# The q/k transposes' evacuation and the score matmuls: one fp32 copy in place of an fp16 high/low pair

A Trainium2 kernel in raw Bass, reviewed for correctness before it was run.

## The reference

~~~python
import numpy as np
import jax
import jax.numpy as jnp
def _softmax(x, axis=-1):
    return jax.nn.softmax(x, axis=axis)
def _gelu(x):
    return jax.nn.gelu(x, approximate=True)
def _silu(x):
    return jax.nn.silu(x)
def _sigmoid(x):
    return jax.nn.sigmoid(x)
def _layernorm(x, axis=-1, eps=1e-05):
    m = jnp.mean(x, axis=axis, keepdims=True)
    v = jnp.var(x, axis=axis, keepdims=True)
    return (x - m) / jnp.sqrt(v + eps)
def _scatter_add(tgt, idx, src, axis=0):
    return tgt.at[idx].add(src)
def _segment_sum(src, seg, n):
    return jax.ops.segment_sum(src, seg, n)
kernel_name = 'mk_decoder_preln_d1_seqx_r4_97a3f2'
def setup_inputs(seed: int=0):
    np.random.seed(seed)
    _w = jnp.asarray
    def _rec_inputs():
        import jax
        import jax.numpy as jnp
        _rk = jax.random.key(seed)
        x = 7.22e-05 + 1 * jax.random.normal(jax.random.fold_in(_rk, 1), (32, 112, 256), jnp.float32)
        _lenS = 112 - jax.random.randint(jax.random.fold_in(_rk, 7), (32,), 0, max(1, 112 // 4) + 1, jnp.int32)
        _lenS2 = 375 - jax.random.randint(jax.random.fold_in(_rk, 8), (32,), 0, max(1, 375 // 4) + 1, jnp.int32)
        _ctx_1024P = jax.random.normal(jax.random.fold_in(_rk, 11), (32, 16, 256), jnp.float32)
        _ctx_1024c = jax.random.dirichlet(jax.random.fold_in(_rk, 511), 0.3 * jnp.ones((16,), jnp.float32), (32, 375))
        _ctx_1024t = jnp.einsum('bsk,bkd->bsd', _ctx_1024c, _ctx_1024P)
        _ctx_1024t = _ctx_1024t * jax.lax.rsqrt(jnp.mean(jnp.square(_ctx_1024t)) + 1e-12) * 0.953939
        ctx_1024 = -4.77421e-07 + 0.031248 * (_ctx_1024t + 0.3 * jax.random.normal(jax.random.fold_in(_rk, 611), (32, 375, 256), jnp.float32))
        return (x, ctx_1024)
    x, ctx_1024 = _rec_inputs()
    def _L0_attn_setup():
        import jax, jax.numpy as jnp
        import numpy as np
        NORM_EPS = 1e-06
        QK_SCALE = 1.0 / 128.0
        ROTARY_BASE = 2500
        INFTY_APPROX = 1e+30
        B, T, M, H, D = (2, 512, 256, 8, 128)
        def _rmsnorm(x, eps=NORM_EPS):
            ms = jnp.mean(jnp.square(x), axis=-1, keepdims=True)
            return x / jnp.sqrt(ms + eps)
        def _rope(x, base=ROTARY_BASE):
            length, width = (x.shape[-2], x.shape[-1])
            half = width // 2
            pos = jnp.arange(length, dtype=x.dtype)[:, None]
            freqs = jnp.power(jnp.asarray(base, x.dtype), -jnp.arange(half, dtype=x.dtype) / half)[None, :]
            rad = pos * freqs
            cos = jnp.cos(rad)[None, None]
            sin = jnp.sin(rad)[None, None]
            even, odd = jnp.split(x, 2, axis=-1)
            return jnp.concatenate([even * cos - odd * sin, even * sin + odd * cos], axis=-1)
        key = jax.random.key(seed)
        ks = jax.random.split(key, 5)
        std = M ** (-0.5)
        return {'x': jax.random.normal(ks[0], (B, T, M), jnp.float32), 'wq': jax.random.normal(ks[1], (M, H, D), jnp.float32) * std, 'wk': jax.random.normal(ks[2], (M, H, D), jnp.float32) * std, 'wv': jax.random.normal(ks[3], (M, H, D), jnp.float32) * std, 'wo': jax.random.normal(ks[4], (H, D, M), jnp.float32) * std}
    _L0_attn_all = _L0_attn_setup()
    _L0_attn_in = {k: v for k, v in _L0_attn_all.items() if k in ('wq', 'wk', 'wv', 'wo')}
    del _L0_attn_all
    def _L0_xattn_setup():
        import jax, jax.numpy as jnp
        import numpy as np
        E, T, H, F = (8, 256, 256, 1024)
        key = jax.random.key(seed)
        k1, k2, k3 = jax.random.split(key, 3)
        x = jax.random.normal(k1, (E, T, H), dtype=jnp.float32)
        w1 = jax.random.normal(k2, (E, F, H), dtype=jnp.float32) * (1.0 / np.sqrt(H))
        w2 = jax.random.normal(k3, (E, F, H), dtype=jnp.float32) * (1.0 / np.sqrt(F))
        return {'x': x, 'w1': w1, 'w2': w2}
    _L0_xattn_all = _L0_xattn_setup()
    _L0_xattn_in = {k: v for k, v in _L0_xattn_all.items() if k in ()}
    del _L0_xattn_all
    def _L0_ffn_setup():
        import jax, jax.numpy as jnp
        import numpy as np
        def fixed_quant(x, width, frac_width):
            scale = jnp.float32(2.0 ** frac_width)
            imax = jnp.float32(2 ** (width - 1) - 1)
            imin = jnp.float32(-2 ** (width - 1))
            return jnp.clip(jnp.round(x * scale), imin, imax) / scale
        IN_F, HID_F, OUT_F = (256, 1024, 256)
        B, S = (4, 512)
        ACT_Q = (8, 4)
        W_Q = (8, 6)
        BIAS_Q = (8, 6)
        def quantized_linear(x, w, b):
            xq = fixed_quant(x, *ACT_Q)
            wq = fixed_quant(w, *W_Q)
            bq = fixed_quant(b, *BIAS_Q)
            return jnp.einsum('bsi,oi->bso', xq, wq) + bq
        def quantized_relu(x):
            return jax.nn.relu(fixed_quant(x, *ACT_Q))
        key = jax.random.key(seed)
        k_x, k_w1, k_b1, k_w2, k_b2 = jax.random.split(key, 5)
        x = jax.random.normal(k_x, (B, S, IN_F), dtype=jnp.float32)
        w1 = jax.random.normal(k_w1, (HID_F, IN_F), dtype=jnp.float32) / np.sqrt(IN_F)
        b1 = jax.random.normal(k_b1, (HID_F,), dtype=jnp.float32) / np.sqrt(IN_F)
        w2 = jax.random.normal(k_w2, (OUT_F, HID_F), dtype=jnp.float32) / np.sqrt(HID_F)
        b2 = jax.random.normal(k_b2, (OUT_F,), dtype=jnp.float32) / np.sqrt(HID_F)
        return {'x': x, 'w1': w1, 'b1': b1, 'w2': w2, 'b2': b2}
    _L0_ffn_all = _L0_ffn_setup()
    _L0_ffn_in = {k: v for k, v in _L0_ffn_all.items() if k in ('w1', 'b1', 'w2', 'b2')}
    del _L0_ffn_all
    return {'x': x, 'ctx_1024': ctx_1024, 'L0_attn_wq': _L0_attn_in['wq'], 'L0_attn_wk': _L0_attn_in['wk'], 'L0_attn_wv': _L0_attn_in['wv'], 'L0_attn_wo': _L0_attn_in['wo'], 'L0_ffn_w1': _L0_ffn_in['w1'], 'L0_ffn_b1': _L0_ffn_in['b1'], 'L0_ffn_w2': _L0_ffn_in['w2'], 'L0_ffn_b2': _L0_ffn_in['b2']}
def reference(x, ctx_1024, L0_attn_wq, L0_attn_wk, L0_attn_wv, L0_attn_wo, L0_ffn_w1, L0_ffn_b1, L0_ffn_w2, L0_ffn_b2):
    import jax
    import jax.numpy as jnp
    def _L0_attn_ref(x, wq, wk, wv, wo):
        import jax, jax.numpy as jnp
        import numpy as np
        NORM_EPS = 1e-06
        QK_SCALE = 1.0 / 128.0
        ROTARY_BASE = 2500
        INFTY_APPROX = 1e+30
        B, T, M, H, D = (2, 512, 256, 8, 128)
        def _rmsnorm(x, eps=NORM_EPS):
            ms = jnp.mean(jnp.square(x), axis=-1, keepdims=True)
            return x / jnp.sqrt(ms + eps)
        def _rope(x, base=ROTARY_BASE):
            length, width = (x.shape[-2], x.shape[-1])
            half = width // 2
            pos = jnp.arange(length, dtype=x.dtype)[:, None]
            freqs = jnp.power(jnp.asarray(base, x.dtype), -jnp.arange(half, dtype=x.dtype) / half)[None, :]
            rad = pos * freqs
            cos = jnp.cos(rad)[None, None]
            sin = jnp.sin(rad)[None, None]
            even, odd = jnp.split(x, 2, axis=-1)
            return jnp.concatenate([even * cos - odd * sin, even * sin + odd * cos], axis=-1)
        q = jnp.einsum('bim,mhd->bhid', x, wq)
        k = jnp.einsum('bim,mhd->bhid', x, wk)
        v = jnp.einsum('bim,mhd->bhid', x, wv)
        q = _rmsnorm(q)
        k = _rmsnorm(k)
        q = _rope(q)
        k = _rope(k)
        mult = jnp.asarray(QK_SCALE ** 0.5, q.dtype)
        s = jnp.einsum('bhid,bhjd->bhij', q * mult, k * mult)
        t = s.shape[-1]
        mask = (jnp.arange(t)[:, None] < jnp.arange(t)[None, :]).astype(s.dtype)
        s = s - jnp.asarray(INFTY_APPROX, s.dtype) * mask[None, None]
        p = jax.nn.softmax(s, axis=-1)
        o = jnp.einsum('bhij,bhjd->bhid', p, v)
        return jnp.einsum('bhid,hdm->bim', o, wo)
    def _L0_xattn_ref(x, w1, w2):
        import jax, jax.numpy as jnp
        import numpy as np
        E, T, H, F = (8, 256, 256, 1024)
        h = jnp.einsum('eth,efh->etf', x, w1)
        g = jax.nn.gelu(h, approximate=True)
        out = jnp.einsum('etf,efh->eth', g, w2)
        return out
    def _L0_ffn_ref(x, w1, b1, w2, b2):
        import jax, jax.numpy as jnp
        import numpy as np
        def fixed_quant(x, width, frac_width):
            scale = jnp.float32(2.0 ** frac_width)
            imax = jnp.float32(2 ** (width - 1) - 1)
            imin = jnp.float32(-2 ** (width - 1))
            return jnp.clip(jnp.round(x * scale), imin, imax) / scale
        IN_F, HID_F, OUT_F = (256, 1024, 256)
        B, S = (4, 512)
        ACT_Q = (8, 4)
        W_Q = (8, 6)
        BIAS_Q = (8, 6)
        def quantized_linear(x, w, b):
            xq = fixed_quant(x, *ACT_Q)
            wq = fixed_quant(w, *W_Q)
            bq = fixed_quant(b, *BIAS_Q)
            return jnp.einsum('bsi,oi->bso', xq, wq) + bq
        def quantized_relu(x):
            return jax.nn.relu(fixed_quant(x, *ACT_Q))
        h = quantized_linear(x, w1, b1)
        h = quantized_relu(h)
        out = quantized_linear(h, w2, b2)
        return out
    x = x + _L0_attn_ref(_layernorm(x, axis=-1), L0_attn_wq, L0_attn_wk, L0_attn_wv, L0_attn_wo)
    x = x + _L0_xattn_ref(_layernorm(x, axis=-1), ctx_1024, ctx_1024)
    x = x + _L0_ffn_ref(_layernorm(x, axis=-1), L0_ffn_w1, L0_ffn_b1, L0_ffn_w2, L0_ffn_b2)
    return x
_drawn_inputs = setup_inputs
def setup_inputs(seed=0):
    import zlib
    import numpy as np
    out = dict(_drawn_inputs(seed))
    spreads = {}
    factors = {'L0_ffn_b2': 3.336}
    for name, (base, spread) in spreads.items():
        noise = np.random.default_rng([zlib.crc32(name.encode()), seed]).standard_normal(out[name].shape)
        drawn = base * np.exp(spread * noise) if base else spread * noise
        out[name] = jnp.asarray(drawn.astype(out[name].dtype))
    for name, factor in factors.items():
        out[name] = (out[name] * factor).astype(out[name].dtype)
    return out
~~~

## The kernel before

This version passed the check below.

Parts that the change does not touch are left out, as marked.

~~~python
from contextlib import ExitStack
from typing import Any, NamedTuple
import numpy as np
import concourse.bass as bass
from concourse import mybir
F32 = mybir.dt.float32
F16 = mybir.dt.float16
F32R = mybir.dt.float32r
BF16 = mybir.dt.bfloat16
I16 = mybir.dt.int16
ACT = mybir.ActivationFunctionType
ALU = mybir.AluOpType
AX_X = mybir.AxisListType.X
P = 128
BANK = 512
SLOTS = 4
UNROLL = 4
LN_EPS, RMS_EPS = 1e-5, 1e-6
QK_SCALE = 1.0 / 128.0
QK_LIFT = 32.0
GELU_C0 = float(np.sqrt(2.0 / np.pi))
GELU_C1 = GELU_C0 * 0.044715
ACT_FRAC, W_FRAC = 16.0, 64.0
Q_MIN, Q_MAX = -128.0, 127.0
ROTARY_BASE = 2500
class Batch(NamedTuple):
    base: Any
    off: int
    def plus(self, d):
        return Batch(self.base, self.off + d)
    def inside(self, total):
        return not isinstance(self.base, int) or 0 <= self.base + self.off < total
    def has(self, d):
        return not isinstance(self.base, int) or self.base + self.off - d >= 0
FIRST, SECOND, THIRD = Batch(0, -1), Batch(0, 0), Batch(0, 1)
def done(j):
# ... lines 37 to 41 left out
def decoder_layer(nc, x, ctx_rows, wq, wk, wv, wo, w1, b1, w2, b2, tables, out):
    B, T, M = x.shape
    S = ctx_rows.shape[1]
    _, H, D = wq.shape
    HD = H * D
    F = w1.shape[0]
    MC = M // P
    FC = F // P
    SC = 3
    SP = S // SC
    HH = H // 2
    HALF = D // 2
    VW = D + 1
    OH = BANK // VW
    assert S == SC * SP and D == P and HH * T <= BANK and SP <= P and B % UNROLL == 0 and UNROLL % SLOTS == 0
    with ExitStack() as stack:
        def sb(name, shape, dt=F32):
            return stack.enter_context(nc.sbuf_tensor(name, shape, dt))
        def sem(name):
            return stack.enter_context(nc.semaphore(name))
# ... lines 62 to 83 left out
        b1_raw = sb("b1_raw", [P, FC])
        b1_int = sb("b1_int", [P, FC], I16)
        b1_clip = sb("b1_clip", [P, FC])
        b1_col = sb("b1_col", [P, FC])
        b2_raw = sb("b2_raw", [T, M])
        b2_int = sb("b2_int", [T, M], I16)
        b2_clip = sb("b2_clip", [T, M])
        b2_rows = sb("b2_rows", [T, M])
        x_in = sb("x_in", [T, SLOTS, M])
        ctx_in = sb("ctx_in", [SP, 2, SC, M])
        ctx_hi = sb("ctx_hi", [SP, SC, M], F32R)
        ctx_lo = sb("ctx_lo", [SP, SC, M], F32R)
        stat = [sb(f"stat{n}", [T, 6]) for n in range(3)]
        mv = [sb(f"mv{n}", [T, 2]) for n in range(3)]
        ve = [sb(f"ve{n}", [T, 1]) for n in range(3)]
        rstd = [sb(f"rstd{n}", [T, 1]) for n in range(3)]
        wait_cell = sb("wait_cell", [1, 3])
        pool_cell = sb("pool_cell", [1, 1])
        xn1 = sb("xn1", [T, M])
        xnT_hi = sb("xnT_hi", [P, MC, T], F32R)
        xnT_lo = sb("xnT_lo", [P, MC, T], F32R)
        sq = sb("sq", [T, 2, HD])
        turn_c = sb("turn_c", [T, 2, HD])
        turn_s = sb("turn_s", [T, 2, HD])
        ss = sb("ss", [T, 2, H])
        ms = sb("ms", [T, 2, H])
        rms = sb("rms", [T, 2, H])
        qkn = sb("qkn", [T, 2, HD])
        qkT_hi = sb("qkT_hi", [P, 2, H * T], F16)
        qkT_lo = sb("qkT_lo", [P, 2, H * T], F16)
        v_sb = sb("v_sb", [T, H, VW])
        rden = sb("rden", [T, H])
        oT_hi = sb("oT_hi", [P, H, T], F32R)
        oT_lo = sb("oT_lo", [P, H, T], F32R)
        x2 = sb("x2", [T, 2, M])
        xn2 = sb("xn2", [T, M])
        xn2T = sb("xn2T", [P, MC, T])
        ctxT = sb("ctxT", [P, MC, S])
        h_sq = sb("h_sq", [SP, SC * T])
        h_t = sb("h_t", [SP, SC * T])
        g = sb("g", [SP, SC * T])
        g_hi = sb("g_hi", [SP, SC, T], F32R)
        g_lo = sb("g_lo", [SP, SC, T], F32R)
        x3 = sb("x3", [T, M])
        x3b = sb("x3b", [T, M])
        xq_int = sb("xq_int", [T, M], I16)
        xq = sb("xq", [T, M], BF16)
        xqT = sb("xqT", [P, MC, T], BF16)
        f_int = sb("f_int", [P, FC * T], I16)
        f_q = sb("f_q", [P, FC, T], BF16)
        y_all = sb("y_out", [P, SLOTS, M])
        y_out = y_all[0:T]
        w1_int = sb("w1_int", [P, FC, M], I16)
        w2_int = y_all[:, :, :].rearrange("p a m -> p (a m)").bitcast(I16).rearrange("p (c f) -> p c f", c=MC)
        psum = stack.enter_context(nc.psum_tensor("psum", [P, 8, BANK], F32))
        def bank(n, width, dt=F32):
            return psum[:, n, 0:width] if dt == F32 else psum[:, n, :].bitcast(dt)[:, 0:width]
        qT_ps, kT_ps = psum[:, 0:2, 0:HH * T], psum[:, 2:4, 0:HH * T]
        q_ps, k_ps, v_ps = psum[0:T, 4:6, :], psum[0:T, 2:4, :], psum[0:T, 0:2, :]
        s_ps = psum[0:T, 0:2, 0:HH * T]
        o_ps = psum[0:T, 4:7, 0:OH * VW]
        oT_ps = psum[:, 2:4, 0:HH * T]
        y_ps = bank(6, M)[0:T]
        xn2T_ps = bank(6, MC * T)
        h_ps = bank(7, SC * T)[0:SP]
        ctx_ps = bank(7, M)[0:T]
        xqT_ps = bank(7, MC * T, BF16)
        f_ps = psum[:, 4:6, 0:FC // 2 * T]
        f2_ps = bank(7, M)[0:T]
        ctxT_ps = psum[:, 0:2, 0:S]
        xnT_ps = bank(0, MC * T)
        ident_in, table_in, wo_in, w1_in, w2_in, b_in = map(sem, (
            "ident_in", "table_in", "wo_in", "w1_in", "w2_in", "b_in"))
        qkv_in = [sem(f"w{n}{c}_in") for n in "qkv" for c in range(MC)]
        x_landed = [sem(f"x_landed{s}") for s in range(SLOTS)]
        ctx_landed = [sem(f"ctx_landed{s}") for s in range(SLOTS)]
        out_stored = [sem(f"out_stored{s}") for s in range(SLOTS)]
        ident_b_done, const_done, w_hi_done, w_lo_done, wo_done = map(sem, (
            "ident_b_done", "const_done", "w_hi_done", "w_lo_done", "wo_done"))
        w_int_done, w_q_done, wT_ready, wT_copied, b_int_done, b_clip_done, b_done = map(sem, (
            "w_int_done", "w_q_done", "wT_ready", "wT_copied", "b_int_done", "b_clip_done", "b_done"))
        xnT_ready, q_ready, k_ready, v_ready, qT_ready, kT_ready, s_ready, o_ready = map(sem, (
            "xnT_ready", "q_ready", "k_ready", "v_ready", "qT_ready", "kT_ready", "s_ready", "o_ready"))
        oT_ready, y_ready, xn2T_ready, ctxT_ready, h_ready, ctxout_ready, xqT_ready, f_ready, f2_ready = map(sem, (
            "oT_ready", "y_ready", "xn2T_ready", "ctxT_ready", "h_ready", "ctxout_ready", "xqT_ready", "f_ready", "f2_ready"))
        xnT_hi_done, q_squared, k_squared, v_copied, qT_hi_done, kT_hi_done = map(sem, (
            "xnT_hi_done", "q_squared", "k_squared", "v_copied", "qT_hi_done", "kT_hi_done"))
        qT_lo_done, kT_lo_done = sem("qT_lo_done"), sem("kT_lo_done")
        exp_done, p_done, oT_hi_done, xn2T_copied, ctxT_copied, h_squared, tanh_done, xqT_copied, f_int_done = map(sem, (
            "exp_done", "p_done", "oT_hi_done", "xn2T_copied", "ctxT_copied", "h_squared", "tanh_done", "xqT_copied", "f_int_done"))
        stat_done = [sem(f"stat_done{n}") for n in range(3)]
        mv_done = [sem(f"mv_done{n}") for n in range(3)]
        ve_done = [sem(f"ve_done{n}") for n in range(3)]
        rstd_done = [sem(f"rstd_done{n}") for n in range(3)]
        xn1_done, xnT_lo_done, q_summed, k_summed, q_cos_done, k_cos_done, q_sin_done, k_sin_done, q_turned, k_turned = map(sem, (
            "xn1_done", "xnT_lo_done", "q_summed", "k_summed", "q_cos_done", "k_cos_done", "q_sin_done", "k_sin_done", "q_turned", "k_turned"))
        q_ms_done, k_ms_done, q_rms_done, k_rms_done, q_normed, k_normed, rden_done, on_done = map(sem, (
            "q_ms_done", "k_ms_done", "q_rms_done", "k_rms_done", "q_normed", "k_normed", "rden_done", "on_done"))
        oT_lo_done, x2_done, xn2_done, h_u_done, g_done, x3_done = map(sem, (
            "oT_lo_done", "x2_done", "xn2_done", "h_u_done", "g_done", "x3_done"))
        g_hi_done, g_lo_done, ctx_hi_done, ctx_lo_done = map(sem, (
            "g_hi_done", "g_lo_done", "ctx_hi_done", "ctx_lo_done"))
        x3b_done, xq_int_done, xq_done, f_q_done, out_done = map(sem, (
            "x3b_done", "xq_int_done", "xq_done", "f_q_done", "out_done"))
        qk_summed, qk_turned = (q_summed, k_summed), (q_turned, k_turned)
        cos_done, sin_done = (q_cos_done, k_cos_done), (q_sin_done, k_sin_done)
        qk_ms_done, qk_rms_done, qk_normed = (q_ms_done, k_ms_done), (q_rms_done, k_rms_done), (q_normed, k_normed)
        qk_squared = (q_squared, k_squared)
        def iterations(eng, body):
            end = B - UNROLL
            for i in (FIRST, SECOND, THIRD):
                body(i)
            for n in range(2, UNROLL):
                body(Batch(0, n))
            with eng.Fori(1, end // UNROLL) as turn:
                base = eng.snap(turn * UNROLL)
# ... lines 200 to 205 left out
        def _(sp):
# ... lines 207 to 235 left out
            def body(i):
# ... lines 237 to 241 left out
                nxt = c.plus(2)
                if c.inside(B) and nxt.inside(B):
                    sp.wait_ge(ctx_lo_done, done(c))
                    load_ctx(nxt)
                nxt = b.plus(SLOTS)
                if b.inside(B) and nxt.inside(B):
                    sp.wait_ge(x2_done, done(b))
                    load_x(nxt)
# ... lines 250 to 253 left out
        def _(pool):
# ... lines 255 to 273 left out
            def split_ctx(j):
                pool.wait_ge(ctx_hi_done, done(j))
                pool.tensor_tensor(ctx_lo[:, :, :], ctx_in[:, j.off % 2], ctx_hi[:, :, :].bitcast(F32),
                                   ALU.subtract).then_inc(ctx_lo_done, 1)
            def add_b2(j):
                pool.wait_ge(x3_done, done(j))
# ... lines 280 to 286 left out
            def body(i):
                a, b, c, d, n, m = i, i.plus(-1), i.plus(-2), i.plus(-3), i.plus(1), i.plus(2)
                A, B_, C, D_, N, M_ = (j.inside(B) for j in (a, b, c, d, n, m))
                if i is FIRST:
                    root(0, n)
                if B_ and not A:
                    mask_later_keys(b)
                if C:
                    split_ctx(c)
                if B_ and A:
                    mask_later_keys(b)
                if A:
# ... lines 299 to 311 left out
        def _(dve):
# ... lines 313 to 331 left out
            def normalise_x(j):
                dve.wait_ge(rstd_done[0], done(j))
                dve.tensor_scalar(xn1[:, :], x_in[:, j.off % SLOTS, :], mv[0][:, 0:1], rstd[0][:, 0:1],
                                  ALU.subtract, ALU.mult).then_inc(xn1_done, 1)
            def split_xnT(j):
                dve.wait_ge(xnT_hi_done, done(j))
                dve.tensor_tensor(xnT_lo[:, :, :].rearrange("p c t -> p (c t)"), xnT_ps,
                                  xnT_hi[:, :, :].rearrange("p c t -> p (c t)").bitcast(F32),
                                  ALU.subtract).then_inc(xnT_lo_done, 1)
            def split_projection(n):
                for c in range(MC):
                    dve.wait_ge(w_hi_done, n * MC + c + 1)
                    dve.tensor_tensor(wqkv_lo[:, c, n, :], w_raw[:, c, n, :], wqkv_hi[:, c, n, :].bitcast(F32),
                                      ALU.subtract).then_inc(w_lo_done, 1)
            def clip_weights(n):
                dve.wait_ge(w_int_done, n + 1)
# ... lines 348 to 358 left out
            def split_wo(n):
                dve.wait_ge(wo_done, 1)
                hs = slice(n * HH, (n + 1) * HH)
                dve.tensor_tensor(wo_lo[:, hs, :], wo_raw[:, hs, :], wo_hi[:, hs, :].bitcast(F32),
                                  ALU.subtract).then_inc(wo_done, 1)
            def normalise_x2(j):
                dve.wait_ge(rstd_done[1], done(j))
                dve.tensor_scalar(xn2[:, :], x2[:, j.off % 2, :], mv[1][:, 0:1], rstd[1][:, 0:1],
                                  ALU.subtract, ALU.mult).then_inc(xn2_done, 1)
            def sum_squares(w, j, hs=slice(0, H)):
                dve.wait_ge(qk_squared[w], done(j))
# ... lines 370 to 372 left out
            def turn_cos(w, j):
                dve.wait_ge(qk_squared[w], done(j))
                dve.tensor_tensor(turn_c[:, w, :].rearrange("t (b h d) -> t b h d", b=2, d=D),
                                  (q_ps, k_ps)[w].rearrange("t b (h d) -> t b h d", d=D),
                                  cos_t[:, :].unsqueeze(1).unsqueeze(1).broadcast_to([T, 2, HH, D]),
                                  ALU.mult).then_inc(cos_done[w], 1)
            def turn_sin(w, j):
# ... lines 380 to 397 left out
                dve.wait_ge(tanh_done, done(j))
                dve.scalar_tensor_tensor(out=g[:, :], in0=h_t[:, :], scalar=1.0,
                                         in1=h_ps, op0=ALU.add, op1=ALU.mult).then_inc(g_done, 1)
            def invert_sums(j):
                dve.wait_ge(o_ready, done(j))
                full = H // OH
                rest = H - full * OH
                for ps, hs, nb in ((o_ps[:, 0:full, :], slice(0, full * OH), full),
                                   (o_ps[:, full:full + 1, 0:rest * VW], slice(full * OH, H), 1)):
                    dve.reciprocal(rden[:, hs].rearrange("t (b h) -> t b h", b=nb).unsqueeze(3),
                                   ps.rearrange("t b (h e) -> t b h e", e=VW)[:, :, :, D:VW]).then_inc(rden_done, 1)
            def split_g(j):
                dve.wait_ge(g_hi_done, done(j))
                dve.tensor_tensor(g_lo[:, :, :].rearrange("s c t -> s (c t)"), g[:, :],
                                  g_hi[:, :, :].rearrange("s c t -> s (c t)").bitcast(F32),
                                  ALU.subtract).then_inc(g_lo_done, 1)
            def residual_ctx(j):
                dve.wait_ge(ctxout_ready, done(j))
                dve.scalar_tensor_tensor(out=x3[:, :], in0=ctx_ps, scalar=0.5, in1=x2[:, j.off % 2, :],
                                         op0=ALU.mult, op1=ALU.add).then_inc(x3_done, 1)
                dve.wait_ge(x3_done, done(j))
                layer_stats((2, x3[:, :], j))
            def quantise_x3(j):
                dve.wait_ge(rstd_done[2], done(j))
                dve.tensor_scalar(xq_int[:, :], x3[:, :], mv[2][:, 0:1], rstd[2][:, 0:1],
                                  ALU.subtract, ALU.mult).then_inc(xq_int_done, 1)
                dve.wait_ge(xq_int_done, done(j))
                fixed(xq[:, :], xq_int[:, :]).then_inc(xq_done, 1)
            def split_qkT(w, j):
                dve.wait_ge((qT_hi_done, kT_hi_done)[w], done(j))
                dve.tensor_tensor(qkT_lo[:, w, :].rearrange("p (b n) -> p b n", b=2), (qT_ps, kT_ps)[w],
                                  qkT_hi[:, w, :].rearrange("p (b n) -> p b n", b=2),
                                  ALU.subtract).then_inc((qT_lo_done, kT_lo_done)[w], 1)
            def split_oT(n, j):
                dve.wait_ge(oT_hi_done, half(j, n))
                hs = slice(n * HH, (n + 1) * HH)
                dve.tensor_tensor(oT_lo[:, hs, :].rearrange("p h t -> p (h t)"), oT_ps[:, n, :],
                                  oT_hi[:, hs, :].rearrange("p h t -> p (h t)").bitcast(F32),
                                  ALU.subtract).then_inc(oT_lo_done, 1)
            def clip_hidden(j):
                for n in range(2):
                    dve.wait_ge(f_int_done, half(j, n))
                    dve.tensor_scalar(f_q[:, n * FC // 2:(n + 1) * FC // 2, :].rearrange("p c t -> p (c t)"),
                                      f_int[:, n * FC // 2 * T:(n + 1) * FC // 2 * T], Q_MAX, None,
                                      ALU.min).then_inc(f_q_done, 1)
            def residual_attention(j):
                dve.wait_ge(y_ready, done(j))
                dve.tensor_tensor(x2[:, j.off % 2, :], y_ps, x_in[:, j.off % SLOTS, :], ALU.add).then_inc(x2_done, 1)
            def residual_out(j):
                dve.wait_ge(f2_ready, done(j))
                dve.wait_ge(x3b_done, done(j))
                if j.has(SLOTS):
                    dve.wait_ge(out_stored[j.off % SLOTS], landed(j.plus(-SLOTS)))
                dve.scalar_tensor_tensor(out=y_out[:, j.off % SLOTS, :], in0=f2_ps, scalar=1.0 / (ACT_FRAC * W_FRAC),
                                         in1=x3b[:, :], op0=ALU.mult, op1=ALU.add).then_inc(out_done, 1)
            def body(i):
                a, b, c, d, n, m = i, i.plus(-1), i.plus(-2), i.plus(-3), i.plus(1), i.plus(2)
                A, B_, C, D_, N, M_ = (j.inside(B) for j in (a, b, c, d, n, m))
                if i is FIRST:
                    wait_x(n)
                    layer_stats(x_rows(n))
                    normalise_x(n)
                    split_xnT(n)
                    for w in range(3):
                        split_projection(w)
                    dve.wait_ge(ident_in, 16)
                    dve.tensor_copy(ident_b[:, :], ident[:, :]).then_inc(ident_b_done, 1)
                    wait_x(m)
                    layer_stats(x_rows(m))
                    return
                if i is SECOND:
                    normalise_x(n)
                    dve.wait_ge(table_in, 32)
                    turn_cos(0, a)
                    turn_sin(0, a)
                    sum_squares(0, a).then_inc(q_summed, 1)
                    split_xnT(n)
                    turn(0, a)
                    sum_squares(1, a).then_inc(k_summed, 1)
                    turn_cos(1, a)
                    turn_sin(1, a)
                    turn(1, a)
                    normalise_k(a)
                    clip_weights(0)
                    return
                if B_:
                    split_qkT(0, b)
                if i is THIRD:
                    split_wo(0)
                if C and A:
                    normalise_x2(c)
                if B_:
                    split_qkT(1, b)
                if C and not A:
                    normalise_x2(c)
                if i is THIRD:
                    wait_x(n)
                    layer_stats(x_rows(n))
                    clip_weights(1)
                    fixed_biases()
                if D_:
                    residual_out(d)
                if A:
                    turn_cos(0, a)
                    turn_sin(0, a)
                    sum_squares(0, a).then_inc(q_summed, 1)
                if C:
                    gelu_inner(c)
                if N:
                    normalise_x(n)
                if C:
                    gelu_outer(c)
                if A:
                    turn(0, a)
                if C:
                    split_g(c)
                if A:
                    turn_cos(1, a)
                if B_:
                    invert_sums(b)
                if A:
                    turn_sin(1, a)
# ... lines 520 to 523 left out
                if A:
                    sum_squares(1, a, slice(0, HH))
                if B_:
                    split_oT(0, b)
                if C:
                    quantise_x3(c)
                if A:
                    sum_squares(1, a, slice(HH, H)).then_inc(k_summed, 1)
                if B_:
                    split_oT(1, b)
# ... lines 534 to 544 left out
                    dve.wait_ge(x2_done, done(b))
                if B_ or M_:
                    layer_stats(*([x2_rows(b)] if B_ else []), *([x_rows(m)] if M_ else []))
                if C:
                    clip_hidden(c)
            iterations(dve, body)
        @block.scalar
        def _(act):
            def copy(dst, src):
                return act.activation(dst, src, ACT.Copy)
            def split_projections():
                split_xnT(Batch(0, 0))
                for n in range(3):
                    for c in range(MC):
                        act.wait_ge(qkv_in[n * MC + c], 16)
                        copy(wqkv_hi[:, c, n, :], w_raw[:, c, n, :]).then_inc(w_hi_done, 1)
            def round_weights(n):
                act.wait_ge((w1_in, w2_in)[n], 16)
                act.activation((w1_int[:, :, :], w2_int)[n], (w1_raw, w2_raw)[n], ACT.Copy,
                               scale=W_FRAC).then_inc(w_int_done, 1)
            def split_wo():
                act.wait_ge(wo_in, 16)
                copy(wo_hi[:, :, :], wo_raw).then_inc(wo_done, 1)
            def copy_wT(n):
                act.wait_ge(wT_ready, n + 1)
                dst = (w1T[:, :, :, :].rearrange("p m c f -> p m (c f)"),
                       w2T[:, :, :].rearrange("p (b c) m -> p b (c m)", b=2))[n]
                copy(dst, psum[:, 6:8, :].bitcast(BF16)).then_inc(wT_copied, 1)
            def split_qkT(w, j):
                act.wait_ge((qT_ready, kT_ready)[w], done(j))
                copy(qkT_hi[:, w, :].rearrange("p (b n) -> p b n", b=2),
                     (qT_ps, kT_ps)[w]).then_inc((qT_hi_done, kT_hi_done)[w], 1)
            def square_qk(w, j):
                act.wait_ge((q_ready, k_ready)[w], done(j))
                act.activation(sq[:, w, :].rearrange("t (b n) -> t b n", b=2), (q_ps, k_ps)[w],
                               ACT.Square, scale=1.0 / (D ** 0.5 * QK_LIFT)).then_inc(qk_squared[w], 1)
            def copy_xn2T(j):
                act.wait_ge(xn2T_ready, done(j))
                copy(xn2T[:, :, :].rearrange("p c t -> p (c t)"), xn2T_ps).then_inc(xn2T_copied, 1)
            def softmax_exp(j):
                act.wait_ge(s_ready, done(j))
                act.activation(p_sb[:, :].rearrange("k (b n) -> k b n", b=2), s_ps, ACT.Exp,
                               scale=QK_SCALE / QK_LIFT ** 2).then_inc(exp_done, 1)
            def square_h(j):
                act.wait_ge(h_ready, done(j))
                act.activation(h_sq[:, :], h_ps, ACT.Square, scale=GELU_C1 ** 0.5).then_inc(h_squared, 1)
            def tanh_h(j):
                act.wait_ge(h_u_done, done(j))
                act.activation(h_t[:, :], h_t[:, :], ACT.Tanh).then_inc(tanh_done, 1)
            def split_g(j):
                act.wait_ge(g_done, done(j))
                copy(g_hi[:, :, :].rearrange("s c t -> s (c t)"), g[:, :]).then_inc(g_hi_done, 1)
            def split_ctx(j):
                act.wait_ge(ctx_landed[j.off % SLOTS], landed(j))
                if j.has(1):
                    act.wait_ge(ctxout_ready, done(j.plus(-1)))
                copy(ctx_hi[:, :, :], ctx_in[:, j.off % 2]).then_inc(ctx_hi_done, 1)
            def copy_v(n, j):
                act.wait_ge(v_ready, half(j, n))
                copy(v_sb[:, n * HH:(n + 1) * HH, 0:D],
                     v_ps[:, n, :].rearrange("t (h d) -> t h d", d=D)).then_inc(v_copied, 1)
            def split_oT(n, j):
                act.wait_ge(oT_ready, half(j, n))
                copy(oT_hi[:, n * HH:(n + 1) * HH, :].rearrange("p h t -> p (h t)"),
                     oT_ps[:, n, :]).then_inc(oT_hi_done, 1)
            def normalise_o(n, j):
                act.wait_ge(rden_done, 2 * done(j))
                for h in range(n * HH, (n + 1) * HH):
                    last = act.activation(on[:, h * D:(h + 1) * D], o_ps[:, h // OH, (h % OH) * VW:(h % OH) * VW + D],
                                          ACT.Copy, scale=rden[:, h:h + 1])
                last.then_inc(on_done, 1)
            def normalise_q(n, j):
                if n == 0:
                    act.wait_ge(q_turned, done(j))
                    act.wait_ge(q_rms_done, done(j))
                for h in range(n * HH, (n + 1) * HH):
                    last = act.activation(qkn[:, 0, h * D:(h + 1) * D], turn_c[:, 0, h * D:(h + 1) * D],
                                          ACT.Copy, scale=rms[:, 0, h:h + 1])
                if n == 1:
                    last.then_inc(q_normed, 1)
            def copy_xqT(j):
                act.wait_ge(xqT_ready, done(j))
                copy(xqT[:, :, :].rearrange("p c t -> p (c t)"), xqT_ps).then_inc(xqT_copied, 1)
            def hidden(j):
                for c in range(FC):
# ... lines 630 to 632 left out
                                          f_ps[:, c // (FC // 2), (c % (FC // 2)) * T:(c % (FC // 2) + 1) * T],
                                          ACT.Relu, bias=b1_col[:, c:c + 1], scale=1.0 / W_FRAC)
                    if c % (FC // 2) == FC // 2 - 1:
                        last.then_inc(f_int_done, 1)
            def copy_ctxT(j):
                act.wait_ge(ctxT_ready, done(j))
                copy(ctxT[:, :, :], ctxT_ps).then_inc(ctxT_copied, 1)
            def split_xnT(j):
                act.wait_ge(xnT_ready, done(j))
                copy(xnT_hi[:, :, :].rearrange("p c t -> p (c t)"), xnT_ps).then_inc(xnT_hi_done, 1)
            def body(i):
                a, b, c, d, n, m = i, i.plus(-1), i.plus(-2), i.plus(-3), i.plus(1), i.plus(2)
                A, B_, C, D_, N, M_ = (j.inside(B) for j in (a, b, c, d, n, m))
                if i is FIRST:
                    split_projections()
                    return
                if i is SECOND:
                    square_qk(0, a)
                    square_qk(1, a)
                    copy_v(0, a)
                    copy_v(1, a)
                    split_xnT(n)
                    round_weights(0)
                    normalise_q(0, a)
                    normalise_q(1, a)
                    round_weights(1)
                    return
                if B_:
                    split_qkT(0, b)
                if i is THIRD:
                    split_wo()
                if B_:
                    split_qkT(1, b)
                if i is THIRD:
                    copy_wT(0)
                if A:
                    square_qk(0, a)
                if B_ and not A:
                    softmax_exp(b)
                if C:
                    copy_xn2T(c)
                    split_ctx(c)
                if B_ and A:
                    softmax_exp(b)
                if C:
                    square_h(c)
                    tanh_h(c)
                if i is THIRD:
                    copy_wT(1)
                if C:
                    split_g(c)
                if A:
                    square_qk(1, a)
                if B_:
                    copy_ctxT(b)
                    normalise_o(0, b)
                    normalise_o(1, b)
                    split_oT(0, b)
                if A:
                    copy_v(0, a)
                    normalise_q(0, a)
# ... lines 694 to 702 left out
                if C:
                    if isinstance(c.base, int) and c.base + c.off == 0:
                        act.wait_ge(b_done, 2)
                    hidden(c)
            iterations(act, body)
        @block.tensor
        def _(pe):
            def split_products(dst, pairs, first=True, last=True):
                terms = [(lh, rh) for l, r in pairs for lh, rh in ((l[0], r[0]), (l[0], r[1]), (l[1], r[0]))]
                for k, (lh, rh) in enumerate(terms):
                    product = pe.matmul(dst, lh, rh, start=first and k == 0, stop=last and k == len(terms) - 1)
                return product
            def transpose_w1():
# ... lines 716 to 722 left out
            def transpose_w2():
                pe.wait_ge(w_q_done, 2)
                pe.wait_ge(wT_copied, 1)
                for c in range(FC):
                    for m in range(MC):
                        at = (c % (FC // 2)) * M + m * P
                        last = pe.transpose(psum[:, 6 + c // (FC // 2), :].bitcast(BF16)[:, at:at + P],
                                            w2_q[:, m, :].rearrange("o (p c) -> o c p", c=FC)[:, c, :], ident_b[:, :])
                last.then_inc(wT_ready, 1)
            def project(w, j, ps, ready, only=None):
                for group in ([only] if only is not None else range(HD // BANK),):
                    for c in range(MC):
                        if i_first(j):
                            pe.wait_ge(w_lo_done, w * MC + c + 1)
                        for left, rights in ((xnT_hi, (wqkv_hi, wqkv_lo)), (xnT_lo, (wqkv_hi,))):
                            for n in group:
                                for right in rights:
                                    last = pe.matmul(ps[:, n, :], left[:, c, :], right[:, c, w, n * BANK:(n + 1) * BANK],
                                                     start=c == 0 and left is xnT_hi and right is wqkv_hi,
                                                     stop=c == MC - 1 and left is xnT_lo)
                    last.then_inc(ready, 1)
            def transpose_qk(w, j):
                pe.wait_ge(qk_normed[w], done(j))
                for h in range(H):
                    last = pe.transpose((qT_ps, kT_ps)[w][:, h // HH, (h % HH) * T:(h % HH + 1) * T],
                                        qkn[:, w, h * D:(h + 1) * D], ident[0:T, 0:T])
                last.then_inc((qT_ready, kT_ready)[w], 1)
            def scores(j):
                pe.wait_ge(qT_lo_done, done(j))
                pe.wait_ge(kT_lo_done, done(j))
                for h in range(H):
                    at = slice(h * T, (h + 1) * T)
                    last = split_products(s_ps[:, h // HH, (h % HH) * T:(h % HH + 1) * T],
                                          [((qkT_hi[:, 1, at], qkT_lo[:, 1, at]), (qkT_hi[:, 0, at], qkT_lo[:, 0, at]))])
                last.then_inc(s_ready, 1)
            def weigh_values(j):
                pe.wait_ge(p_done, done(j))
                pe.wait_ge(v_copied, half(j, 1))
                for h in range(H):
                    at = (h % OH) * VW
                    last = pe.matmul(o_ps[:, h // OH, at:at + VW], p_sb[:, h * T:(h + 1) * T], v_sb[:, h, :],
                                     start=h % OH == 0, stop=h % OH == OH - 1 or h == H - 1, skip_group_check=True)
                last.then_inc(o_ready, 1)
            def transpose_o(n, j):
                pe.wait_ge(on_done, half(j, n))
                for h in range(n * HH, (n + 1) * HH):
                    last = pe.transpose(oT_ps[:, n, (h % HH) * T:(h % HH + 1) * T],
                                        on[:, h * D:(h + 1) * D], ident[0:T, 0:T])
                last.then_inc(oT_ready, 1)
            def project_out(heads, j):
                for h in heads:
                    if h % HH == 0:
                        if i_first(j):
                            pe.wait_ge(wo_done, 2 + h // HH)
                        pe.wait_ge(oT_lo_done, half(j, h // HH))
                    last = split_products(y_ps, [((oT_hi[:, h, :], oT_lo[:, h, :]), (wo_hi[:, h, :], wo_lo[:, h, :]))],
                                          first=h == 0, last=h == H - 1)
                if h == H - 1:
                    last.then_inc(y_ready, 1)
            def i_first(j):
                return isinstance(j.base, int) and j.base + j.off == 0
            def transpose_rows(dst, src, ready):
                for c in range(MC):
# ... lines 786 to 802 left out
            def ctx_out(j):
                pe.wait_ge(g_lo_done, done(j))
                pe.wait_ge(ctx_lo_done, done(j))
                last = split_products(ctx_ps, [((g_hi[:, c, :], g_lo[:, c, :]), (ctx_hi[:, c, :], ctx_lo[:, c, :]))
                                               for c in range(SC)])
                last.then_inc(ctxout_ready, 1)
# ... lines 809 to 827 left out
            def body(i):
                a, b, c, d, n, m = i, i.plus(-1), i.plus(-2), i.plus(-3), i.plus(1), i.plus(2)
                A, B_, C, D_, N, M_ = (j.inside(B) for j in (a, b, c, d, n, m))
                if i is FIRST:
                    pe.wait_ge(ident_in, 16)
                if A:
                    pe.wait_ge(xnT_lo_done, done(a))
                if B_ and i is not THIRD:
                    pe.wait_ge(v_copied, half(b, 1))
                    transpose_qk(0, b)
                    transpose_qk(1, b)
# ... lines 839 to 844 left out
                if i is THIRD:
                    pe.wait_ge(v_copied, half(b, 1))
                    transpose_qk(0, b)
                    pe.wait_ge(k_sin_done, done(b))
                    transpose_qk(1, b)
                    transpose_w1()
                if D_:
                    out_units(d)
                if B_ and not A:
                    scores(b)
                if C:
                    pe.wait_ge(xn2_done, done(c))
                    transpose_rows(xn2T_ps, xn2, xn2T_ready)
                if B_ and A:
                    scores(b)
                if i is THIRD:
# ... lines 861 to 890 left out
                if N:
                    pe.wait_ge(xn1_done, done(n))
                    if A:
                        pe.wait_ge(v_copied, half(a, 0))
                    transpose_rows(xnT_ps, xn1, xnT_ready)
                if B_:
                    project_out(range(0, HH // 2), b)
                if C:
                    transpose_xq(c)
                if B_:
                    project_out(range(HH // 2, HH), b)
                if C:
                    hidden_units(c)
                if B_:
                    project_out(range(HH, H), b)
            iterations(pe, body)
def tables_of(T, D):
# ... lines 908 to 916 left out
def kernel(x, ctx_1024, L0_attn_wq, L0_attn_wk, L0_attn_wv, L0_attn_wo, L0_ffn_w1, L0_ffn_b1, L0_ffn_w2, L0_ffn_b2):
# ... lines 918 to 924 left out
    args = [nc.dram_tensor(n, a.shape, mybir.dt.from_np(a.dtype), kind="ExternalInput").ap() for n, a in arrays.items()]
    out = nc.dram_tensor("out_y", x.shape, F32, kind="ExternalOutput").ap()
# ... lines 927 to 930 left out
~~~

## The change

The change simplifies the attention scores. The transposed q and k used to be evacuated as an fp16 high part by ScalarE and an fp16 remainder by VectorE, and each head's scores took three products. Now ScalarE copies the transposes once into a single fp32 `qkT`, and TensorE does one fp32 matmul per head. VectorE loses two full-width subtractions per batch, and `normalise_x2` becomes the first work of its body.

~~~diff
--- before.py
+++ after.py
@@ -3,9 +3,8 @@
 import numpy as np
 import concourse.bass as bass
 from concourse import mybir
 F32 = mybir.dt.float32
-F16 = mybir.dt.float16
 F32R = mybir.dt.float32r
 BF16 = mybir.dt.bfloat16
 I16 = mybir.dt.int16
 ACT = mybir.ActivationFunctionType
@@ -108,10 +107,9 @@
         ss = sb("ss", [T, 2, H])
         ms = sb("ms", [T, 2, H])
         rms = sb("rms", [T, 2, H])
         qkn = sb("qkn", [T, 2, HD])
-        qkT_hi = sb("qkT_hi", [P, 2, H * T], F16)
-        qkT_lo = sb("qkT_lo", [P, 2, H * T], F16)
+        qkT = sb("qkT", [P, 2, H * T])
         v_sb = sb("v_sb", [T, H, VW])
         rden = sb("rden", [T, H])
         oT_hi = sb("oT_hi", [P, H, T], F32R)
         oT_lo = sb("oT_lo", [P, H, T], F32R)
@@ -165,11 +163,10 @@
         xnT_ready, q_ready, k_ready, v_ready, qT_ready, kT_ready, s_ready, o_ready = map(sem, (
             "xnT_ready", "q_ready", "k_ready", "v_ready", "qT_ready", "kT_ready", "s_ready", "o_ready"))
         oT_ready, y_ready, xn2T_ready, ctxT_ready, h_ready, ctxout_ready, xqT_ready, f_ready, f2_ready = map(sem, (
             "oT_ready", "y_ready", "xn2T_ready", "ctxT_ready", "h_ready", "ctxout_ready", "xqT_ready", "f_ready", "f2_ready"))
-        xnT_hi_done, q_squared, k_squared, v_copied, qT_hi_done, kT_hi_done = map(sem, (
-            "xnT_hi_done", "q_squared", "k_squared", "v_copied", "qT_hi_done", "kT_hi_done"))
-        qT_lo_done, kT_lo_done = sem("qT_lo_done"), sem("kT_lo_done")
+        xnT_hi_done, q_squared, k_squared, v_copied, qT_copied, kT_copied = map(sem, (
+            "xnT_hi_done", "q_squared", "k_squared", "v_copied", "qT_copied", "kT_copied"))
         exp_done, p_done, oT_hi_done, xn2T_copied, ctxT_copied, h_squared, tanh_done, xqT_copied, f_int_done = map(sem, (
             "exp_done", "p_done", "oT_hi_done", "xn2T_copied", "ctxT_copied", "h_squared", "tanh_done", "xqT_copied", "f_int_done"))
         stat_done = [sem(f"stat_done{n}") for n in range(3)]
         mv_done = [sem(f"mv_done{n}") for n in range(3)]
@@ -422,13 +419,8 @@
                 dve.tensor_scalar(xq_int[:, :], x3[:, :], mv[2][:, 0:1], rstd[2][:, 0:1],
                                   ALU.subtract, ALU.mult).then_inc(xq_int_done, 1)
                 dve.wait_ge(xq_int_done, done(j))
                 fixed(xq[:, :], xq_int[:, :]).then_inc(xq_done, 1)
-            def split_qkT(w, j):
-                dve.wait_ge((qT_hi_done, kT_hi_done)[w], done(j))
-                dve.tensor_tensor(qkT_lo[:, w, :].rearrange("p (b n) -> p b n", b=2), (qT_ps, kT_ps)[w],
-                                  qkT_hi[:, w, :].rearrange("p (b n) -> p b n", b=2),
-                                  ALU.subtract).then_inc((qT_lo_done, kT_lo_done)[w], 1)
             def split_oT(n, j):
                 dve.wait_ge(oT_hi_done, half(j, n))
                 hs = slice(n * HH, (n + 1) * HH)
                 dve.tensor_tensor(oT_lo[:, hs, :].rearrange("p h t -> p (h t)"), oT_ps[:, n, :],
@@ -479,17 +471,11 @@
                     turn(1, a)
                     normalise_k(a)
                     clip_weights(0)
                     return
-                if B_:
-                    split_qkT(0, b)
                 if i is THIRD:
                     split_wo(0)
-                if C and A:
-                    normalise_x2(c)
-                if B_:
-                    split_qkT(1, b)
-                if C and not A:
+                if C:
                     normalise_x2(c)
                 if i is THIRD:
                     wait_x(n)
                     layer_stats(x_rows(n))
@@ -569,12 +555,12 @@
                 act.wait_ge(wT_ready, n + 1)
                 dst = (w1T[:, :, :, :].rearrange("p m c f -> p m (c f)"),
                        w2T[:, :, :].rearrange("p (b c) m -> p b (c m)", b=2))[n]
                 copy(dst, psum[:, 6:8, :].bitcast(BF16)).then_inc(wT_copied, 1)
-            def split_qkT(w, j):
+            def copy_qkT(w, j):
                 act.wait_ge((qT_ready, kT_ready)[w], done(j))
-                copy(qkT_hi[:, w, :].rearrange("p (b n) -> p b n", b=2),
-                     (qT_ps, kT_ps)[w]).then_inc((qT_hi_done, kT_hi_done)[w], 1)
+                copy(qkT[:, w, :].rearrange("p (b n) -> p b n", b=2),
+                     (qT_ps, kT_ps)[w]).then_inc((qT_copied, kT_copied)[w], 1)
             def square_qk(w, j):
                 act.wait_ge((q_ready, k_ready)[w], done(j))
                 act.activation(sq[:, w, :].rearrange("t (b n) -> t b n", b=2), (q_ps, k_ps)[w],
                                ACT.Square, scale=1.0 / (D ** 0.5 * QK_LIFT)).then_inc(qk_squared[w], 1)
@@ -657,13 +643,13 @@
                     normalise_q(1, a)
                     round_weights(1)
                     return
                 if B_:
-                    split_qkT(0, b)
+                    copy_qkT(0, b)
                 if i is THIRD:
                     split_wo()
                 if B_:
-                    split_qkT(1, b)
+                    copy_qkT(1, b)
                 if i is THIRD:
                     copy_wT(0)
                 if A:
                     square_qk(0, a)
@@ -747,14 +733,14 @@
                     last = pe.transpose((qT_ps, kT_ps)[w][:, h // HH, (h % HH) * T:(h % HH + 1) * T],
                                         qkn[:, w, h * D:(h + 1) * D], ident[0:T, 0:T])
                 last.then_inc((qT_ready, kT_ready)[w], 1)
             def scores(j):
-                pe.wait_ge(qT_lo_done, done(j))
-                pe.wait_ge(kT_lo_done, done(j))
+                pe.wait_ge(qT_copied, done(j))
+                pe.wait_ge(kT_copied, done(j))
                 for h in range(H):
                     at = slice(h * T, (h + 1) * T)
-                    last = split_products(s_ps[:, h // HH, (h % HH) * T:(h % HH + 1) * T],
-                                          [((qkT_hi[:, 1, at], qkT_lo[:, 1, at]), (qkT_hi[:, 0, at], qkT_lo[:, 0, at]))])
+                    last = pe.matmul(s_ps[:, h // HH, (h % HH) * T:(h % HH + 1) * T],
+                                     qkT[:, 1, at], qkT[:, 0, at], start=True, stop=True)
                 last.then_inc(s_ready, 1)
             def weigh_values(j):
                 pe.wait_ge(p_done, done(j))
                 pe.wait_ge(v_copied, half(j, 1))
~~~

## The check

The check is the build for the chip, then a run in the instruction-level simulator with its race detector on. The run must end, and the outputs must be finite and agree with the reference within bounds. The ways it can end:

A. it passes
B. a data race: two accesses to the same memory (SBUF, PSUM or DRAM) that nothing orders, a PSUM bank conflict among them
C. a semaphore race: a wait that different increments can meet, or an increment or clear that is not ordered with a wait and can change what the wait sees
D. deadlock or hang: instructions wait on each other for ever, whether the build finds the cycle, the simulator stops, or the run times out
E. NaN or inf turns up in an output or on the way
F. wrong values: finite, but they differ from the reference by more than the check allows
G. a read of memory that was never written or still holds another tile's data, or an access out of bounds
H. the build refuses the kernel: no space, an operand or instruction that the hardware rules do not allow, or a check of the builder such as low-precision accumulation
I. the chip stops the program with an error

## The review, before the run

**New chain.** PE `transpose_qk` raises `qT_ready`/`kT_ready`. ACT `copy_qkT` waits on them, copies PSUM to `qkT[:, w, :]` and raises `qT_copied`/`kT_copied`. `scores` waits on both with `done(j)`. Each semaphore gains one per batch from a single instruction, so counts match waits on every trip, drain included.

**qkT reuse.** `copy_qkT(0, b)` overwrites what `scores(c)` read one body earlier. It waits for `qT_ready(b)`, raised by PE after `scores(c)` in program order. ACT's own `softmax_exp(c)` also waited for `s_ready(c)`. Safe.

**PSUM banks 0:2 and 2:4.** `s_ps` reuses the `qT_ps` banks. The only reader left is ACT, covered by `qT_copied`. `k_ps` shares 2:4 with `kT_ps`. The k projection is in omitted lines and appears to follow `scores`, whose `kT_copied` wait covers it as `kT_lo_done` did.

**Ordering lost on DVE.** DVE no longer waits for ACT's copies at the top of the body.
- `turn_c[:, 0]` is rewritten by `turn_cos(0, a)` while ACT `normalise_q(b)` reads it. `turn_cos` waits for `q_squared(a)`. ACT raises that after `copy_qkT(0, b)`, which waited on `qT_ready(b)`, itself behind `q_normed(b)`. Ordered.
- `qkn[:, 1]` is rewritten by `normalise_k(a)` against PE `transpose_qk(1, b)`. DVE has by then waited for `k_squared(a)`, which ACT raises after its `kT_ready(b)` wait. Ordered.
- `xn2` is rewritten by the now earlier `normalise_x2(c)` against the previous batch's PE transpose. The previous body's GELU steps reached DVE through `h_squared` and `tanh_done`, both downstream of that transpose. Ordered.
- `xn1`, `g_lo`, `oT_lo` and `f_q` are guarded by `xnT_hi_done`, `ctxout_ready`, `oT_hi_done` and `f2_ready`. None used the removed waits.

**Ordering lost on PE.** `scores` used to prove that DVE had finished the previous body.
- In steady state PE waits for `xn2_done(c)` before `scores(b)`. That comes from the first DVE work of the body, so the same knowledge remains.
- In the drain, `out_units(d)` precedes `scores` and must consume the hidden activations that end the previous DVE body.
- In THIRD, `qk_normed[1]` covers most of SECOND, and `transpose_w1` needs the clipped w1. What is lost is `split_wo(0)`, and `project_out` waits for it with `pe.wait_ge(wo_done, 2 + h // HH)`.

**Least trusted place.** `p_sb`, `on`, `wo_raw`, `w1_raw`, `w2_raw`, `w1_q` and `w2_q` are declared in omitted lines and probably share storage. `split_wo(0)` sat between the two old DVE splits, so `s_ready(0)` once implied it was done. If `p_sb` lay over the first half of `wo_raw`, `softmax_exp(0)` would now race with it. Space freed earliest is the w1/w2 staging, which ACT itself reads in SECOND, so that overlay is unlikely.

**Deadlock.** Waits are only removed or replaced by their own predecessors (`qT_copied` stands where `qT_hi_done` did). No new cycle can form.

**Space and names.** Two fp16 tensors of 2·896 elements take 7168 bytes per partition, and one fp32 tensor takes the same. Two semaphores go. The omitted lines are unchanged, so they should not name `F16` or the removed semaphores.

**Operand rules.** `qkT[:, 1, at]` and `qkT[:, 0, at]` are [128, 112] fp32, giving [112, 112] in one bank. The context scores already multiply fp32 `xn2T` and `ctxT`. Four heads fill 448 of 512 columns, each with `start=True, stop=True`. The PSUM page of the Trainium skill says such a start clears bits, not data, and nothing accumulates later, so earlier heads stay intact.

**Numerics.** k is stationary and q moving, as before, so the result is keys by queries. `QK_LIFT` stays in the square's scale and in `QK_SCALE / QK_LIFT ** 2`. The fp32 product also includes the low-by-low term the split dropped, so error should not grow before the FFN quantiser.

Chances: A 87%, B 6%, C 1%, D 1%, E 1%, F 1%, G 1%, H 2%, I 0%.

Forecast: A

## The result

The version passed the check. It also gave the right result on a Trainium2 chip.

## Why

The version passed the check with the race detector on, and a Trainium2 chip gave the right result. No earlier try and no run with a part left out is shown, so the reasons below are read from the code.

**The new hand-over.** `qkT` has one writer, ACT's `copy_qkT`, and one reader, PE's `scores`. ACT waits on `(qT_ready, kT_ready)[w], done(j)` and raises `qT_copied` or `kT_copied` once per batch. `scores` waits on `pe.wait_ge(qT_copied, done(j))` and `pe.wait_ge(kT_copied, done(j))`, so counts and waits keep step on every trip. Without the second wait, PE could read the k half while ACT was still writing it (not run).

**Banks 0:2.** `s_ps` lies in the same banks as `qT_ps`. Formerly ACT and DVE both read the q transposes before `scores` overwrote them. The change deletes DVE's read along with its semaphore, so ACT's copy is the only reader left to wait for. Had a DVE subtraction of `qT_ps` stayed while PE waited only for ACT, the score matmuls could have overwritten its source (not run).

**Reuse of qkT one batch later.** ACT overwrites `qkT` after the wait for the next `qT_ready`. PE raises that after the previous `scores` in its own order. ACT has also passed `act.wait_ge(s_ready, done(j))` for the previous batch.

**Ordering that DVE used to get from the removed waits.** `turn_cos(0, a)` rewrites the part of `turn_c` that `normalise_q` read for the batch before. It starts with `dve.wait_ge(qk_squared[w], done(j))`. ACT raises that semaphore after `copy_qkT(0, b)`, whose own wait lies behind `q_normed`. For `qkn[:, 1]`, `sum_squares(1, a)` waits for `k_squared` before `normalise_k`, and ACT raises it after waiting for `kT_ready` (`normalise_k` itself, and its call in the later bodies, are in lines left out). The order survives by a longer path through work that has to happen anyway.

**Ordering that PE used to get.** `kT_lo_done` came from DVE, so it also told PE that earlier DVE work had ended. In steady state `pe.wait_ge(xn2_done, done(c))` stands before `scores(b)` and comes from the first DVE step of the body. For the output projection in THIRD, `pe.wait_ge(wo_done, 2 + h // HH)` still covers `split_wo(0)`.

**Score layout and flags.** `qkT[:, 1, at]` is stationary and `qkT[:, 0, at]` moving, so keys stay on the partitions as `p_sb` expects. Swapping the indices would transpose the scores beneath the causal mask (not run). Each head is one closed matmul with `start=True, stop=True`. A later head's start clears status bits in the bank, but no earlier head accumulates again.

**Scale.** The lift by `QK_LIFT` stays in the square's scale and comes out again in `scale=QK_SCALE / QK_LIFT ** 2`. Removing it on one side only would put the softmax input off by a factor of about 1024 (not run).

**Not settled.** Where `p_sb` and `wo_raw` lie is in lines left out. The clean run says that they do not race, but not whether they are disjoint or ordered some other way. The error margin of the single fp32 product is not shown either, only that it was within bounds.

## On a chip

The simulator pass left open the real engine timing on the PSUM banks shared by scores and transposes, and the chip's own arithmetic for the fp32 score matmul. The PSUM page of the Trainium skill says that overlapping accesses of two engines to one bank and quadrant raise an error and can return wrong data. One right result on a Trainium2 chip is shown for these inputs; nothing shown covers repeated runs or other inputs.

## The review in hindsight

The forecast was right. The deciding step was to treat the deleted semaphores as carriers of more than their own data: "DVE no longer waits for ACT's copies at the top of the body", and likewise that `scores` "used to prove that DVE had finished the previous body". The review then found a replacement path for `turn_c`, `qkn` and `xn2`, and named `xn2_done` as what PE still waits for.

The place it trusted least, a possible overlay of `p_sb` on `wo_raw`, could not be closed from the lines printed, and the run shows no race there. Keeping a small chance on B was fair.

One step was left unsupported, though nothing shown proves it wrong. The numerics step says "error should not grow" without a figure. It rests on the fp32 multiply being at least as exact as the fp16 pair, which it did not establish. The fp32 context product that it cites for operand legality shows that the form was accepted, not how close the new scores would come.

## What to carry to other kernels

When a change removes a step on one engine, list every order that the step's semaphore gave indirectly, and find for each the wait that still provides it. Check the buffers that the removed step never touched, since the engine may now start its next work earlier. When one of two readers of a PSUM bank goes, confirm that the wait of the next writer covers every reader that is left.
